# A change to a kernel

A Trainium2 kernel in Tile for eight cores. Each change is traced through the code before it is run; then its result is given, and at the end why.

## The inputs

From the reference program:

~~~python
kernel_name = 'mk_xattn_ffn_d1_seqx_r4_246e97'
~~~

The reference program's inputs, by name, type and shape, before any split over the cores:

~~~text
x: bfloat16 [2, 1024, 256]
ctx_1024: bfloat16 [2, 77, 256]
L0_xattn_Wq: bfloat16 [256, 256]
L0_xattn_bq: bfloat16 [256]
L0_xattn_Wk: bfloat16 [256, 256]
L0_xattn_bk: bfloat16 [256]
L0_ffn_Wr: bfloat16 [256, 8]
L0_ffn_W1: bfloat16 [8, 256, 1024]
L0_ffn_b1: bfloat16 [8, 1024]
L0_ffn_W2: bfloat16 [8, 1024, 256]
L0_ffn_b2: bfloat16 [8, 256]
~~~

## The kernel

This version passes the check below.

~~~python
from concourse import mybir
import concourse.bass as bass
from concourse.libnrt import PhysicalAddress, logical_to_physical_core_id
from concourse.replica_groups import get_dma_mask_from_physical
BF = mybir.dt.bfloat16
F32 = mybir.dt.float32
I16 = mybir.dt.int16
I32 = mybir.dt.int32
U32 = mybir.dt.uint32
PE_, ACT_, DVE_ = mybir.EngineType.PE, mybir.EngineType.Activation, mybir.EngineType.DVE
ALU = mybir.AluOpType
ACTF = mybir.ActivationFunctionType
AX = mybir.AxisListType
NC8 = ("core_a", "core_b", "hbm")
L = 77
C = 56
E = 8
def input_shard_spec():
    return {"x": (None, NC8, None)}
def kernel(tc, ins, outs):
    nc = tc.nc
    x, ctx = ins["x"], ins["ctx_1024"]
    Wq, bq, Wk, bk = (ins["L0_xattn_" + n] for n in ("Wq", "bq", "Wk", "bk"))
    Wr, W1, b1, W2, b2 = (ins["L0_ffn_" + n] for n in ("Wr", "W1", "b1", "W2", "b2"))
    out = outs[0]
    V, S, G, T = nc.vector, nc.scalar, nc.gpsimd, nc.tensor
    groups = [list(range(8))]
    with (
        tc.sbuf_pool(name="sb", bufs=1) as sb,
        tc.psum_pool(name="psy", bufs=1) as psy,
        tc.psum_pool(name="ps", bufs=6) as ps,
    ):
        cnt = [0]
        def sbt(shape, dt, name):
            return sb.tile(shape, dt, name=name)
        def pst(shape, dt=F32):
            cnt[0] += 1
            return ps.tile(shape, dt, tag="ps", name=f"ps{cnt[0]}")
        def scopy(o, i):
            S.activation(o, i, ACTF.Copy)
        ms = tc.manual_schedule()
        ms.__enter__()
        xt = sbt([128, 2, 256], BF, "xt")
        ct = sbt([L, 2, 256], BF, "ct")
        wq = sbt([128, 2, 256], BF, "wq")
        wk = sbt([128, 2, 256], BF, "wk")
        wr = sbt([128, 2, 8], BF, "wr")
        rqk = sbt([4, 128], BF, "rqk")
        rb1 = sbt([64, 128], BF, "rb1")
        b2r = sbt([8, 256], BF, "b2r")
        w1 = sbt([128, E, 2, 1024], BF, "w1")
        w2 = sbt([128, E, 8, 256], BF, "w2")
        nc.sync.dma_start(out=xt[:], in_=x.rearrange("b t d -> t b d"))
        nc.scalar.dma_start(out=wk[:], in_=Wk.rearrange("(k p) d -> p k d", p=128))
        nc.sync.dma_start(out=wq[:], in_=Wq.rearrange("(k p) d -> p k d", p=128))
        nc.scalar.dma_start(out=ct[:], in_=ctx.rearrange("b t d -> t b d"))
        nc.sync.dma_start(out=rqk[0:2, :], in_=bq.rearrange("(k p) -> k p", p=128))
        nc.scalar.dma_start(out=rqk[2:4, :], in_=bk.rearrange("(k p) -> k p", p=128))
        for e in range(E):
            nc.sync.dma_start(out=w1[:, e], in_=W1[e].rearrange("(k p) f -> p k f", p=128))
            nc.sync.dma_start(out=w2[:, e], in_=W2[e].rearrange("(k p) d -> p k d", p=128))
            if e == 1:
                nc.sync.dma_start(out=b2r[:], in_=b2[:, :])
        pid = nc.sync.partition_id()
        ident = sbt([128, 128], BF, "ident")
        ones = sbt([128, 128], BF, "ones")
        zeros = sbt([128, 128], BF, "zeros")
        pw = sbt([128, 2], F32, "pw")
        mean_w = sbt([128, 128], BF, "mean_w")
        eights = sbt([128, 128], BF, "eights")
        w8f = sbt([128, 8], F32, "w8f")
        w8r = sbt([1, 8], BF, "w8r")
        upper8 = sbt([128, 128], BF, "upper8")
        slot = sbt([128, E, C], I16, "slot")
        wrc = sbt([128, 2, 8], F32, "wrc")
        wrh = sbt([128, 2, 2, 9], BF, "wrh")
        V.memset(ones[:], 1.0)
        V.memset(zeros[:], 0.0)
        V.memset(pw[:], -0.5)
        V.memset(mean_w[:], 1.0 / 256)
        V.memset(eights[:], 8.0)
        V.memset(wrh[:, 0, :, 8:9], -1.0 / 256)
        V.memset(wrh[:, 1, :, 8:9], 0.0)
        G.affine_select(out=ident[:], in_=ones[:], compare_op=ALU.is_equal, fill=0.0,
                        base=0, pattern=[[-1, 128]], channel_multiplier=1)
        nc.gpsimd.dma_start(out=wr[:], in_=Wr.rearrange("(k p) e -> p k e", p=128))
        nc.gpsimd.dma_start(out=rb1[:], in_=b1.rearrange("e (k p) -> (e k) p", p=128))
        G.iota(w8f[:], pattern=[[-1, 8]], base=8, channel_multiplier=0,
               allow_small_or_imprecise_dtypes=True)
        G.tensor_copy(w8r[:], w8f[0:1, :])
        G.affine_select(out=upper8[:], in_=eights[:], compare_op=ALU.is_gt, fill=0.0,
                        base=0, pattern=[[1, 128]], channel_multiplier=-1)
        def warm(n):
            pw_ = pst([128, 64])
            for _ in range(n):
                T.matmul(pw_[:], ones[:], ones[:, 0:64], start=True, stop=True)
        fall = [sbt([128, 8, 256], BF, f"fall{b}") for b in range(2)]
        st = sbt([128, 2, 6], F32, "st")
        mv = sbt([128, 2, 2], F32, "mv")
        ve = sbt([128, 2], F32, "ve")
        r1 = sbt([128, 2], F32, "r1")
        xn = sbt([128, 2, 256], BF, "xn")
        xT = sbt([128, 2, 2, 128], BF, "xT")
        A = sbt([128, 2, 256], BF, "A")
        ctxT = sbt([128, 2, 2, L], BF, "ctxT")
        bqk = sbt([128, 4], BF, "bqk")
        b1c = sbt([128, 64], BF, "b1c")
        uv = sbt([128, 4], F32, "uv")
        vb = sbt([128, 2, 128], BF, "vb")
        M = sbt([128, 2, 2, L], BF, "M")
        xnT = sbt([128, 2, 2, 128], BF, "xnT")
        warm(36)
        for b in range(2):
            V.bn_stats(st[:, b], xt[:, b])
        for b in range(2):
            V.bn_aggr(mv[:, b], st[:, b])
        V.tensor_scalar(ve[:], mv[:, :, 1], 1e-5, None, ALU.add)
        G.tensor_tensor(r1[:], ve[:], pw[:], ALU.pow)
        px = pst([128, 2, 2, 128], BF)
        for b in range(2):
            for k in range(2):
                T.transpose(px[:, b, k, :], xt[:, b, k * 128:(k + 1) * 128], ident[:])
        scopy(xT[:], px[:])
        warm(10)
        pas = [None, None]
        for m in (1, 0):
            pas[m] = pst([128, 256])
            for k in range(2):
                T.matmul(pas[m][:], wk[:, k, m * 128:(m + 1) * 128], wq[:, k, :], start=(k == 0), stop=(k == 1))
        V.tensor_scalar(A[:, 1, :], pas[1][:], 1.0 / 32, None, ALU.mult)
        S.activation(A[:, 0, :], pas[0][:], ACTF.Copy, scale=1.0 / 32)
        pr = pst([128, 4], BF)
        T.transpose(pr[:], rqk[:], ident[:4, :4])
        pc = pst([128, 2, 2, L + 1], BF)
        for k in range(2):
            for b in range(2):
                T.transpose(pc[:, k, b, 0:L], ct[:, b, k * 128:(k + 1) * 128], ident[:L, :L])
        scopy(ctxT[:], pc[:, :, :, 0:L])
        pwr = pst([128, 8])
        for k in range(2):
            T.matmul(pwr[:], mean_w[:], wr[:, k, :], start=(k == 0), stop=(k == 1))
        V.tensor_copy(bqk[:], pr[:])
        puv = pst([128, 4])
        for m in range(2):
            for k in range(2):
                T.matmul(puv[:, m:m + 1], wk[:, k, m * 128:(m + 1) * 128], bqk[:, k:k + 1], start=(k == 0), stop=(k == 1))
        for m in range(2):
            for k in range(2):
                T.matmul(puv[:, 2 + m:3 + m], wq[:, k, m * 128:(m + 1) * 128], bqk[:, 2 + k:3 + k], start=(k == 0), stop=(k == 1))
        G.tensor_scalar(xn[:, 1], xt[:, 1], mv[:, 1, 0:1], r1[:, 1:2], ALU.subtract, ALU.mult)
        V.tensor_scalar(xn[:, 0], xt[:, 0], mv[:, 0, 0:1], r1[:, 0:1], ALU.subtract, ALU.mult)
        V.tensor_scalar(uv[:], puv[:], 1.0 / 32, None, ALU.mult)
        V.tensor_tensor(wrc[:], wr[:], pwr[:].unsqueeze(1).to_broadcast([128, 2, 8]), ALU.subtract)
        V.tensor_copy(wrh[:, 0, :, 0:8], wrc[:])
        V.tensor_tensor(wrh[:, 1, :, 0:8], wrc[:], wrh[:, 0, :, 0:8], ALU.subtract)
        G.tensor_copy(vb[:], uv[:, 0:2].unsqueeze(2).to_broadcast([128, 2, 128]))
        warm(4)
        pxn = pst([128, 2, 2, 128], BF)
        for k in range(2):
            T.transpose(pxn[:, 0, k, :], xn[:, 0, k * 128:(k + 1) * 128], ident[:])
        pm = pst([128, 2, 2, L])
        for m in range(2):
            for k in range(2):
                T.matmul(pm[:, m, :, :], A[:, k, m * 128:(m + 1) * 128], ctxT[:, k, :, :], start=(k == 0), stop=(k == 1))
        for k in range(2):
            T.transpose(pxn[:, 1, k, :], xn[:, 1, k * 128:(k + 1) * 128], ident[:])
        S.activation(M[:, 0], pm[:, 0], ACTF.Identity, bias=uv[:, 2:3])
        S.activation(M[:, 1], pm[:, 1], ACTF.Identity, bias=uv[:, 3:4])
        V.tensor_copy(xnT[:], pxn[:])
        G.iota(slot[:], pattern=[[-1, E], [8, C]], base=8, channel_multiplier=0)
        g = sbt([L, 2, 2, 9], BF, "g")
        pg = pst([L, 2, 9])
        for b in range(2):
            for i in range(4):
                k, h_ = i // 2, i % 2
                T.matmul(pg[:, b, :], ctxT[:, k, b, :], wrh[:, h_, k, :], start=(i == 0), stop=(i == 3))
        warm(6)
        psc = pst([128, 2, L])
        for b in range(2):
            for k in range(2):
                T.matmul(psc[:, b], xnT[:, b, k, :], M[:, k, b, :], start=(k == 0), stop=False)
            for k in range(2):
                T.matmul(psc[:, b], vb[:, k, :], ctxT[:, k, b, :], start=False, stop=(k == 1))
        nmx = sbt([128, 2], F32, "nmx")
        Pe = sbt([128, 2, L], F32, "Pe")
        P = sbt([128, 2, L], BF, "P")
        sm = sbt([128, 2], F32, "sm")
        rs = sbt([128, 2], F32, "rs")
        PT = sbt([L, 2, 128], BF, "PT")
        V.tensor_copy(g[:, 0], pg[:])
        V.tensor_reduce(nmx[:], psc[:], AX.X, ALU.max, negate=True)
        V.tensor_tensor(g[:, 1], pg[:], g[:, 0], ALU.subtract)
        for b in range(2):
            S.activation(Pe[:, b], psc[:, b], ACTF.Exp, bias=nmx[:, b:b + 1], accum_out=sm[:, b:b + 1])
        pys = [psy.tile([128, 256], F32, name=f"py{b}") for b in range(2)]
        for b in range(2):
            T.matmul(pys[b][:], ident[:], xt[:, b], start=True, stop=False, skip_group_check=True)
        plg = pst([128, 2, 9])
        T.matmul(plg[:], zeros[:], ones[:, 0:18], start=True, stop=False, skip_group_check=True)
        for b in range(2):
            for i in range(4):
                k, h_ = i // 2, i % 2
                T.matmul(plg[:, b], xT[:, b, k, :], wrh[:, h_, k, :], start=False, stop=False, skip_group_check=True)
        warm(18)
        V.reciprocal(rs[:], sm[:])
        V.tensor_tensor(P[:], Pe[:], rs[:].unsqueeze(2).to_broadcast([128, 2, L]), ALU.mult)
        ppt = pst([L, 2, 128], BF)
        for b in range(2):
            T.transpose(ppt[:, b], P[:, b], ident[:])
        V.tensor_copy(PT[:], ppt[:])
        warm(6)
        for b in range(2):
            for h_ in range(2):
                T.matmul(plg[:, b], PT[:, b], g[:, h_, b, :], start=False, stop=(h_ == 1), skip_group_check=True)
        for b in range(2):
            T.matmul(pys[b][:], PT[:, b], ct[:, b, :], start=False, stop=False, skip_group_check=True)
        warm(20)
        lm = sbt([128, 2], F32, "lm")
        ew = sbt([128, 2, 8], F32, "ew")
        code = sbt([128, 2], F32, "code")
        oh = sbt([128, 2, 8], BF, "oh")
        ohr = sbt([128, 2, 8], F32, "ohr")
        pos = sbt([128, 2], F32, "pos")
        nmu = sbt([128, 2], F32, "nmu")
        mu = sbt([128, 2], F32, "mu")
        nmr = sbt([128, 1], F32, "nmr")
        lg = sbt([128, 2, 8], F32, "lg")
        sq = sbt([128, 256], F32, "sq")
        ssq = sbt([128, 2], F32, "ssq")
        ve2 = sbt([128, 2], F32, "ve2")
        r2 = sbt([128, 2], F32, "r2")
        h = sbt([128, 2, 256], BF, "h")
        nb2 = sbt([128, 2], F32, "nb2")
        el = sbt([128, 2, 8], F32, "el")
        pe = sbt([128, 2], F32, "pe")
        pmx = sbt([128, 2], F32, "pmx")
        ohg = sbt([128, 2, 8], BF, "ohg")
        Sm = sbt([128, 2, E, C], BF, "Sm")
        Sg = sbt([128, 2, E, C], BF, "Sg")
        V.tensor_copy(nmu[:], plg[:, :, 8])
        V.tensor_reduce(lm[:], plg[:, :, 0:8], AX.X, ALU.max)
        for b in range(2):
            S.activation(sq[:], pys[b][:], ACTF.Square, bias=nmu[:, b:b + 1], accum_out=ssq[:, b:b + 1])
        for b in range(2):
            V.scalar_tensor_tensor(ew[:, b], plg[:, b, 0:8], lm[:, b:b + 1], w8f[:], ALU.is_equal, ALU.mult)
        V.tensor_reduce(code[:], ew[:], AX.X, ALU.max)
        V.tensor_tensor(oh[:], w8f[:].unsqueeze(1).to_broadcast([128, 2, 8]),
                        code[:].unsqueeze(2).to_broadcast([128, 2, 8]), ALU.is_equal)
        V.tensor_scalar(mu[:], nmu[:], -1.0, None, ALU.mult)
        V.tensor_copy(lg[:], plg[:, :, 0:8])
        V.tensor_scalar(ve2[:], ssq[:], 1.0 / 256, 1e-5, ALU.mult, ALU.add)
        G.tensor_tensor(r2[:], ve2[:], pw[:], ALU.pow)
        prk = pst([128, 2, 8])
        T.matmul(prk[:], zeros[:], ones[:, 0:16], start=True, stop=False, skip_group_check=True)
        for b in range(2):
            T.matmul(prk[:, b], ones[0:1, :], w8r[:], start=False, stop=False, skip_group_check=True)
        T.matmul(prk[:, 1], eights[:], oh[:, 0], start=False, stop=False, skip_group_check=True)
        for b in range(2):
            T.matmul(prk[:, b], upper8[:], oh[:, b], start=False, stop=True, skip_group_check=True)
        warm(16)
        prb = pst([128, 64], BF)
        T.transpose(prb[:], rb1[:], ident[:64, :64])
        pcnt = pst([128, 8])
        for b in range(2):
            T.matmul(pcnt[:], ones[:], oh[:, b], start=(b == 0), stop=(b == 1))
        warm(24)
        for b in range(2):
            V.tensor_tensor_reduce(ohr[:, b], oh[:, b], prk[:, b], 1.0, 0.0, ALU.mult, ALU.add, pos[:, b:b + 1])
        for b in range(2):
            V.tensor_scalar(Sm[:, b], slot[:], pos[:, b:b + 1], None, ALU.is_equal)
        V.tensor_tensor(nmr[:], nmu[:, 1:2], r2[:, 1:2], ALU.mult)
        S.activation(h[:, 1], pys[1][:], ACTF.Identity, bias=nmr[:], scale=r2[:, 1:2])
        V.tensor_scalar(h[:, 0], pys[0][:], mu[:, 0:1], r2[:, 0:1], ALU.subtract, ALU.mult)
        V.scalar_tensor_tensor(nb2[:], lm[:], -1.0, r2[:], ALU.mult, ALU.mult)
        for b in range(2):
            S.activation(el[:, b], lg[:, b], ACTF.Exp, bias=nb2[:, b:b + 1], scale=r2[:, b:b + 1],
                         accum_out=pe[:, b:b + 1])
        V.tensor_copy(b1c[:], prb[:])
        hs = sbt([128, 2, E, C], BF, "hs")
        pds = {}
        for hf in range(2):
            for k in range(2):
                pd = pst([128, 4, C])
                pds[hf, k] = pd
                for b in range(2):
                    T.matmul(pd[:], h[:, b, k * 128:(k + 1) * 128], Sm[:, b, hf * 4:hf * 4 + 4, :],
                             start=(b == 0), stop=(b == 1))
        for k in range(2):
            V.tensor_copy(hs[:, k, 0:4, :], pds[0, k][:])
        STs = sbt([C, E, 2, 128], BF, "STs")
        ohT = sbt([8, 2, 128], BF, "ohT")
        def build_st(j):
            pt_ = pst([C, 2, 2, 128], BF)
            for i in range(2):
                for b in range(2):
                    T.transpose(pt_[:, i, b, :], Sg[:, b, 2 * j + i, :], ident[:])
            V.tensor_copy(STs[:, 2 * j:2 * j + 2], pt_[:])
        def b2_prep():
            po_ = pst([8, 2, 128], BF)
            for b in range(2):
                T.transpose(po_[:, b, :], ohg[:, b], ident[:])
            V.tensor_copy(ohT[:], po_[:])
        def b2_term():
            for b in range(2):
                T.matmul(pys[b][:], ohT[:, b, :], b2r[:], start=False, stop=False, skip_group_check=True)
        gls = {}
        osb = {}
        def mm1(e):
            gl = sb.tile([128, 8, C], BF, tag="gl", bufs=3, name=f"gl{e}")
            gls[e] = gl
            for hf in range(2):
                p1 = pst([128, 4, C])
                for j in range(4):
                    ft = hf * 4 + j
                    for k in range(2):
                        T.matmul(p1[:, j], w1[:, e, k, ft * 128:(ft + 1) * 128], hs[:, k, e, :],
                                 start=(k == 0), stop=(k == 1))
                z = sb.tile([128, 4, C], BF, tag="z", bufs=4, name=f"z{e}{hf}")
                V.tensor_tensor(z[:], p1[:], b1c[:, e * 8 + hf * 4:e * 8 + hf * 4 + 4].unsqueeze(2).to_broadcast([128, 4, C]), ALU.add)
                S.activation(gl[:, hf * 4:hf * 4 + 4], z[:], ACTF.Gelu)
        def mm2(e):
            p2 = pst([C, 256])
            for ft in range(8):
                T.matmul(p2[:], gls[e][:, ft], w2[:, e, ft, :], start=(ft == 0), stop=(ft == 7))
            o = sb.tile([C, 256], BF, tag="o", bufs=4, name=f"o{e}")
            osb[e] = o
            scopy(o[:], p2[:])
        def comb(e):
            for b in range(2):
                T.matmul(pys[b][:], STs[:, e, b, :], osb[e][:], start=False, stop=(e == E - 1),
                         skip_group_check=True)
        key = sbt([128, 8], F32, "key")
        m8 = sbt([128, 8], F32, "m8")
        i8 = sbt([128, 8], U32, "i8")
        ef = sbt([128, 2], F32, "ef")
        kB = sbt([128, 1], F32, "kB")
        sel = sbt([128, 1], F32, "sel")
        dif = sbt([128, 1], F32, "dif")
        ovd = sbt([128, 2], F32, "ovd")
        ovi = sbt([128, 2], I32, "ovi")
        ovn = sbt([128, 2], I32, "ovn")
        mm1(0)
        V.scalar_tensor_tensor(key[:], pcnt[:], 8.0, w8f[:], ALU.mult, ALU.add)
        V.reciprocal(pmx[:], pe[:])
        for k in range(2):
            V.tensor_copy(hs[:, k, 4:8, :], pds[1, k][:])
        mm1(1)
        for b in range(2):
            V.tensor_scalar(ohg[:, b], oh[:, b], pmx[:, b:b + 1], None, ALU.mult)
            V.tensor_scalar(Sg[:, b], slot[:], pos[:, b:b + 1], pmx[:, b:b + 1], ALU.is_equal, ALU.mult)
        V.max(m8[:], key[:])
        V.max_index(i8[:], m8[:], key[:])
        V.tensor_copy(ef[:], i8[:, 0:2])
        V.tensor_scalar(kB[:], m8[:, 0:1], float(8 * C), None, ALU.subtract)
        V.tensor_tensor(sel[:], kB[:], m8[:, 1:2], ALU.is_gt)
        V.tensor_scalar(ovd[:], ef[:], float(8 * C), None, ALU.subtract)
        V.scalar_tensor_tensor(dif[:], ovd[:, 0:1], float(8 * C), ovd[:, 1:2], ALU.subtract, ALU.subtract)
        V.scalar_tensor_tensor(ovd[:, 1:2], dif[:], sel[:, 0:1], ovd[:, 1:2], ALU.mult, ALU.add)
        V.tensor_tensor(dif[:], ef[:, 0:1], ef[:, 1:2], ALU.subtract)
        V.tensor_copy(ovi[:, 0:1], i8[:, 0:1])
        V.scalar_tensor_tensor(ovi[:, 1:2], dif[:], sel[:, 0:1], ef[:, 1:2], ALU.mult, ALU.add)
        V.tensor_copy(ovn[:, 0:1], m8[:, 0:1])
        V.tensor_tensor(ovn[:, 1:2], kB[:], m8[:, 1:2], ALU.max)
        mm2(0)
        mm1(2)
        mm2(1)
        build_st(0)
        mm1(3)
        b2_prep()
        mm2(2)
        comb(0)
        for e in range(3, E):
            if e + 1 < E:
                mm1(e + 1)
            if e < 6:
                build_st(e - 2)
            if e == 5:
                b2_term()
            mm2(e)
            comb(e - 2)
        comb(E - 2)
        comb(E - 1)
        def overflow(w):
            e = nc.values_load(ovi[0:1, w:w + 1], engines=[PE_, DVE_], min_val=0, max_val=E - 1,
                               skip_runtime_bounds_check_because="an index from max_index over 8 experts")
            pw_ = sb.tile([128, 2], F32, name=f"ov_pos{w}")
            V.tensor_scalar(pw_[:], pos[:], ovd[:, w:w + 1], None, ALU.add)
            s2 = sb.tile([128, 2, C], BF, name=f"ov_s{w}")
            g2 = sb.tile([128, 2, C], BF, name=f"ov_g{w}")
            for b in range(2):
                V.tensor_scalar(s2[:, b], slot[:, 0], pw_[:, b:b + 1], None, ALU.is_equal)
                V.tensor_scalar(g2[:, b], slot[:, 0], pw_[:, b:b + 1], pmx[:, b:b + 1], ALU.is_equal, ALU.mult)
            b1e = sb.tile([128, 8], BF, name=f"ov_b{w}")
            V.tensor_copy(b1e[:], b1c[:].rearrange("p (e f) -> p e f", e=E)[:, bass.ds(e, 1), :].rearrange("p o f -> p (o f)"))
            pd = pst([128, 2, C])
            for k in range(2):
                for b in range(2):
                    T.matmul(pd[:, k], h[:, b, k * 128:(k + 1) * 128], s2[:, b], start=(b == 0), stop=(b == 1))
            hs2 = sb.tile([128, 2, C], BF, name=f"ov_h{w}")
            V.tensor_copy(hs2[:], pd[:])
            pt_ = pst([C, 2, 128], BF)
            for b in range(2):
                T.transpose(pt_[:, b, :], g2[:, b], ident[:])
            st2 = sb.tile([C, 2, 128], BF, name=f"ov_st{w}")
            V.tensor_copy(st2[:], pt_[:])
            gl2 = sb.tile([128, 8, C], BF, name=f"ov_gl{w}")
            z2 = sb.tile([128, 8, C], BF, name=f"ov_z{w}")
            for hf in range(2):
                p1 = pst([128, 4, C])
                for j in range(4):
                    ft = hf * 4 + j
                    for k in range(2):
                        T.matmul(p1[:, j], w1[:, bass.ds(e, 1), k, ft * 128:(ft + 1) * 128].rearrange("p o f -> p (o f)"),
                                 hs2[:, k], start=(k == 0), stop=(k == 1))
                V.tensor_tensor(z2[:, hf * 4:hf * 4 + 4], p1[:],
                                b1e[:, hf * 4:hf * 4 + 4].unsqueeze(2).to_broadcast([128, 4, C]), ALU.add)
                S.activation(gl2[:, hf * 4:hf * 4 + 4], z2[:, hf * 4:hf * 4 + 4], ACTF.Gelu)
            p2 = pst([C, 256])
            for ft in range(8):
                T.matmul(p2[:], gl2[:, ft], w2[:, bass.ds(e, 1), ft, :].rearrange("p o f -> p (o f)"),
                         start=(ft == 0), stop=(ft == 7))
            o2 = sb.tile([C, 256], BF, name=f"ov_o{w}")
            V.tensor_copy(o2[:], p2[:])
            for b in range(2):
                T.matmul(pys[b][:], st2[:, b, :], o2[:], start=False, stop=True, skip_group_check=True)
        why = "a token count"
        n0 = nc.values_load(ovn[0:1, 0:1], engines=[PE_, ACT_, DVE_], min_val=0, max_val=4095,
                            skip_runtime_bounds_check_because=why)
        with tc.If(n0 > 8 * C + 8):
            overflow(0)
            n1 = nc.values_load(ovn[0:1, 1:2], engines=[PE_, ACT_, DVE_], min_val=0, max_val=4095,
                                skip_runtime_bounds_check_because=why)
            with tc.If(n1 > 8 * C + 8):
                overflow(1)
        fins = [sbt([128, 256], BF, f"fin{b}") for b in range(2)]
        V.tensor_copy(fins[0][:], pys[0][:])
        scopy(fins[1][:], pys[1][:])
        ms.__exit__(None, None, None)
        pieces = [(b, slice(q * 64, q * 64 + 64)) for b in range(2) for q in range(2)]
        with tc.collective(replica_groups=groups, shared_outs=[f[:] for f in fall], sems=4) as cc:
            for arm in tc.SwitchCoreId([mybir.EngineType.Pool], n=128):
                rank = arm.logical % 8
                phys = [logical_to_physical_core_id(arm.logical - rank + r, arm.node_id_4) for r in range(8)]
                root = PhysicalAddress.from_phys(phys[0], node_id=arm.pa.node_id)
                for i, (b, q) in enumerate(pieces):
                    cc.remote_dma(
                        fall[b][q, rank], fins[b][q, :], remote_sem=cc.sems[i], pid=root.pnc, routing_id=root.rid,
                        dma_engine_mask=get_dma_mask_from_physical(arm.pa.phys, root.phys))
                if rank == 0:
                    total = sum(get_dma_mask_from_physical(p, root.phys).bit_count() for p in phys)
                    for i, (b, q) in enumerate(pieces):
                        cc.wait_inc(cc.sems[i], total, acquire=[fall[b][q]])
        with tc.If(pid == 0):
            for b, q in pieces:
                nc.sync.dma_start(out=out[b].rearrange("(r t) d -> t r d", t=128)[q], in_=fall[b][q])
~~~

## The check

Each version is built for the chip and then run in the instruction-level simulator with its race detector on. The run must end, and the outputs must be finite and agree with the reference within bounds. A version can fail by a data race, a semaphore race, a deadlock, NaN or inf, wrong values, a read of memory that it has not written, or a refusal by the build. The simulator fills memory that was never written with NaN and refuses most reads of bytes that still belong to an earlier tile. Tile gives a tile its slot at its first write; tiles of one tag take their slots in the order in which the code first writes them, while other ready work may be reordered; a deadlock over slots is found when the kernel is built. The race detector takes semaphore waits and drains, with what follows from them, as order. Queue order serves between TensorE's matmuls and transposes, except in the row-tile case below; on another engine it does not order a compute instruction's write after an earlier compute instruction's read, whatever the distance. It also counts as data races, when nothing orders them, two engines on one PSUM bank and 32-partition quadrant, reads included; two matmuls from different row tiles of one tiling mode into one bank and quadrant; and two Pool instructions in which different Q7 cores both read or both write the same 16 partitions, the cores being counted from each operand's start partition. A wait on an engine's compute instruction covers its earlier compute instructions. Most reads of SBUF or PSUM bytes last written under another tensor's name are refused, padding included.

## Change 1, to the kernel above

~~~diff
--- before.py
+++ after.py
@@ -276,6 +276,34 @@
             S.activation(el[:, b], lg[:, b], ACTF.Exp, bias=nb2[:, b:b + 1], scale=r2[:, b:b + 1],
                          accum_out=pe[:, b:b + 1])
         V.tensor_copy(b1c[:], prb[:])
+        key = sbt([128, 8], F32, "key")
+        m8 = sbt([128, 8], F32, "m8")
+        i8 = sbt([128, 8], U32, "i8")
+        ef = sbt([128, 2], F32, "ef")
+        kB = sbt([128, 1], F32, "kB")
+        sel = sbt([128, 1], F32, "sel")
+        dif = sbt([128, 1], F32, "dif")
+        d2 = sbt([128, 1], F32, "d2")
+        mB = sbt([128, 1], F32, "mB")
+        ovd = sbt([128, 2], F32, "ovd")
+        ovi = sbt([128, 2], I32, "ovi")
+        ovn = sbt([128, 2], I32, "ovn")
+        V.scalar_tensor_tensor(key[:], pcnt[:], 8.0, w8f[:], ALU.mult, ALU.add)
+        V.max(m8[:], key[:])
+        V.max_index(i8[:], m8[:], key[:])
+        G.tensor_copy(ef[:], i8[:, 0:2])
+        V.tensor_scalar(kB[:], m8[:, 0:1], float(8 * C), None, ALU.subtract)
+        V.tensor_tensor(sel[:], kB[:], m8[:, 1:2], ALU.is_gt)
+        V.tensor_tensor(mB[:], kB[:], m8[:, 1:2], ALU.max)
+        G.tensor_scalar(ovd[:], ef[:], float(8 * C), None, ALU.subtract)
+        G.tensor_tensor(dif[:], ef[:, 0:1], ef[:, 1:2], ALU.subtract)
+        G.tensor_scalar(d2[:], dif[:], float(8 * C), sel[:, 0:1], ALU.subtract, ALU.mult)
+        G.tensor_scalar(dif[:], dif[:], sel[:, 0:1], None, ALU.mult)
+        G.tensor_tensor(ovd[:, 1:2], ovd[:, 1:2], d2[:], ALU.add)
+        G.tensor_tensor(ef[:, 1:2], ef[:, 1:2], dif[:], ALU.add)
+        G.tensor_copy(ovi[:], ef[:])
+        G.tensor_copy(ovn[:, 0:1], m8[:, 0:1])
+        G.tensor_copy(ovn[:, 1:2], mB[:])
         hs = sbt([128, 2, E, C], BF, "hs")
         pds = {}
         for hf in range(2):
@@ -329,18 +357,7 @@
             for b in range(2):
                 T.matmul(pys[b][:], STs[:, e, b, :], osb[e][:], start=False, stop=(e == E - 1),
                          skip_group_check=True)
-        key = sbt([128, 8], F32, "key")
-        m8 = sbt([128, 8], F32, "m8")
-        i8 = sbt([128, 8], U32, "i8")
-        ef = sbt([128, 2], F32, "ef")
-        kB = sbt([128, 1], F32, "kB")
-        sel = sbt([128, 1], F32, "sel")
-        dif = sbt([128, 1], F32, "dif")
-        ovd = sbt([128, 2], F32, "ovd")
-        ovi = sbt([128, 2], I32, "ovi")
-        ovn = sbt([128, 2], I32, "ovn")
         mm1(0)
-        V.scalar_tensor_tensor(key[:], pcnt[:], 8.0, w8f[:], ALU.mult, ALU.add)
         V.reciprocal(pmx[:], pe[:])
         for k in range(2):
             V.tensor_copy(hs[:, k, 4:8, :], pds[1, k][:])
@@ -348,19 +365,6 @@
         for b in range(2):
             V.tensor_scalar(ohg[:, b], oh[:, b], pmx[:, b:b + 1], None, ALU.mult)
             V.tensor_scalar(Sg[:, b], slot[:], pos[:, b:b + 1], pmx[:, b:b + 1], ALU.is_equal, ALU.mult)
-        V.max(m8[:], key[:])
-        V.max_index(i8[:], m8[:], key[:])
-        V.tensor_copy(ef[:], i8[:, 0:2])
-        V.tensor_scalar(kB[:], m8[:, 0:1], float(8 * C), None, ALU.subtract)
-        V.tensor_tensor(sel[:], kB[:], m8[:, 1:2], ALU.is_gt)
-        V.tensor_scalar(ovd[:], ef[:], float(8 * C), None, ALU.subtract)
-        V.scalar_tensor_tensor(dif[:], ovd[:, 0:1], float(8 * C), ovd[:, 1:2], ALU.subtract, ALU.subtract)
-        V.scalar_tensor_tensor(ovd[:, 1:2], dif[:], sel[:, 0:1], ovd[:, 1:2], ALU.mult, ALU.add)
-        V.tensor_tensor(dif[:], ef[:, 0:1], ef[:, 1:2], ALU.subtract)
-        V.tensor_copy(ovi[:, 0:1], i8[:, 0:1])
-        V.scalar_tensor_tensor(ovi[:, 1:2], dif[:], sel[:, 0:1], ef[:, 1:2], ALU.mult, ALU.add)
-        V.tensor_copy(ovn[:, 0:1], m8[:, 0:1])
-        V.tensor_tensor(ovn[:, 1:2], kB[:], m8[:, 1:2], ALU.max)
         mm2(0)
         mm1(2)
         mm2(1)
@@ -376,10 +380,15 @@
                 build_st(e - 2)
             if e == 5:
                 b2_term()
-            mm2(e)
+            if e + 1 < E:
+                mm2(e)
             comb(e - 2)
-        comb(E - 2)
-        comb(E - 1)
+        p2 = pst([C, 256])
+        for ft in range(8):
+            T.matmul(p2[:], gls[E - 1][:, ft], w2[:, E - 1, ft, :], start=(ft == 0), stop=(ft == 7))
+            if ft == 3:
+                comb(E - 2)
+        ov_ps = [pst([128, 2, C]), pst([C, 2, 128], BF), pst([128, 4, C]), pst([128, 4, C]), pst([C, 256])]
         def overflow(w):
             e = nc.values_load(ovi[0:1, w:w + 1], engines=[PE_, DVE_], min_val=0, max_val=E - 1,
                                skip_runtime_bounds_check_because="an index from max_index over 8 experts")
@@ -392,13 +401,13 @@
                 V.tensor_scalar(g2[:, b], slot[:, 0], pw_[:, b:b + 1], pmx[:, b:b + 1], ALU.is_equal, ALU.mult)
             b1e = sb.tile([128, 8], BF, name=f"ov_b{w}")
             V.tensor_copy(b1e[:], b1c[:].rearrange("p (e f) -> p e f", e=E)[:, bass.ds(e, 1), :].rearrange("p o f -> p (o f)"))
-            pd = pst([128, 2, C])
+            pd = ov_ps[0]
             for k in range(2):
                 for b in range(2):
                     T.matmul(pd[:, k], h[:, b, k * 128:(k + 1) * 128], s2[:, b], start=(b == 0), stop=(b == 1))
             hs2 = sb.tile([128, 2, C], BF, name=f"ov_h{w}")
             V.tensor_copy(hs2[:], pd[:])
-            pt_ = pst([C, 2, 128], BF)
+            pt_ = ov_ps[1]
             for b in range(2):
                 T.transpose(pt_[:, b, :], g2[:, b], ident[:])
             st2 = sb.tile([C, 2, 128], BF, name=f"ov_st{w}")
@@ -406,7 +415,7 @@
             gl2 = sb.tile([128, 8, C], BF, name=f"ov_gl{w}")
             z2 = sb.tile([128, 8, C], BF, name=f"ov_z{w}")
             for hf in range(2):
-                p1 = pst([128, 4, C])
+                p1 = ov_ps[2 + hf]
                 for j in range(4):
                     ft = hf * 4 + j
                     for k in range(2):
@@ -415,7 +424,7 @@
                 V.tensor_tensor(z2[:, hf * 4:hf * 4 + 4], p1[:],
                                 b1e[:, hf * 4:hf * 4 + 4].unsqueeze(2).to_broadcast([128, 4, C]), ALU.add)
                 S.activation(gl2[:, hf * 4:hf * 4 + 4], z2[:, hf * 4:hf * 4 + 4], ACTF.Gelu)
-            p2 = pst([C, 256])
+            p2 = ov_ps[4]
             for ft in range(8):
                 T.matmul(p2[:], gl2[:, ft], w2[:, bass.ds(e, 1), ft, :].rearrange("p o f -> p (o f)"),
                          start=(ft == 0), stop=(ft == 7))
@@ -432,6 +441,9 @@
                                 skip_runtime_bounds_check_because=why)
             with tc.If(n1 > 8 * C + 8):
                 overflow(1)
+        osb[E - 1] = sbt([C, 256], BF, "o_last")
+        scopy(osb[E - 1][:], p2[:])
+        comb(E - 1)
         fins = [sbt([128, 256], BF, f"fin{b}") for b in range(2)]
         V.tensor_copy(fins[0][:], pys[0][:])
         scopy(fins[1][:], pys[1][:])
~~~

### Trace

1. The hunks, in order.
 - Hunk 1 moves the overflow bookkeeping (`key`, `m8`, `i8`, `ef`, `kB`, `sel`, `dif`, `ovd`, `ovi`, `ovn`) to just after `V.tensor_copy(b1c[:], prb[:])`. It adds `d2` and `mB`, each [128,1] F32, and moves ten operations to Pool.
 - Hunks 2 and 3 delete the old copies of that bookkeeping.
 - Hunk 4 skips `mm2(7)`, writes its eight matmuls inline into a `ps` tile `p2` with `comb(6)` after ft = 3, and requests five `ps` tiles as `ov_ps`.
 - Hunks 5 to 7 make `overflow` use `ov_ps[0..4]` in place of fresh tiles.
 - Hunk 8 evacuates `p2` into `o_last` after the `If` and runs `comb(7)` there.

2. Arithmetic of the bookkeeping. Let a = ef0, b = ef1, and 8C = 448.
 - Old: `ovd0 = a-448`. With sel = 1, `dif = (a-448)-448-(b-448) = a-b-448`, so `ovd1 = b-448+a-b-448 = a-896`. With sel = 0 it is b-448.
 - New: `ovd = (a-448, b-448)`, `dif = a-b`, `d2 = (a-b-448)*sel`, then `ovd1 += d2`, giving a-896 or b-448. These are equal.
 - Index: the new `dif = (a-b)*sel` followed by `ef[:, 1:2] += dif` gives a or b, as before.
 - Does any line read `ef` after it changed? `ovd` and the first `dif` are written before the in-place add, and `G.tensor_copy(ovi[:], ef[:])` wants the changed value. All values are small integers, exact in fp32, so the int32 conversions lose nothing.
 - `ovn[:, 1:2]` is a copy of `mB = max(kB, m8[1])`, the same value as before.

3. Operand legality on Pool. The Trainium skill's PSUM page says that GpSimd cannot touch PSUM. Which added line reads PSUM? Of the bookkeeping lines only `V.scalar_tensor_tensor(key[:], pcnt[:], 8.0, w8f[:], ...)`, on VectorE, with one PSUM tensor. Every G line names SBUF tiles: `i8`, `ef`, `ovd`, `dif`, `d2`, `sel`, `m8`, `mB`. The pointer scalar `sel[:, 0:1]` is F32 [128,1], and its companion in the `d2` line is an immediate. Operators are add, subtract and mult. The U32-to-F32 and F32-to-I32 copies are plain one-input copies. No refusal shows here.

4. Order on Pool. The Trainium skill's GPSIMD page warns that consecutive Pool instructions are no barrier between Q7 cores. Here every operand starts at partition 0 and covers 128 partitions, so core k reads and writes only partitions 16k to 16k+15 throughout, and no two cores share partitions.
 - Same-core reuse: `d2` reads `dif`, then `G.tensor_scalar(dif[:], dif[:], ...)` rewrites it; `dif` and `ovd` read `ef`, then `ef[:, 1:2]` is rewritten. Queue order does not serve for a write after a read, so a wait is needed.
 - These are ordinary accesses to tiles outside any critical section, so Tile traces RAW, WAR and WAW on them and emits the semaphores. `ms` fixes the schedule, and no printed line sets a semaphore by hand in this block.

5. Order between VectorE and Pool. Pool needs `i8`, `sel`, `m8` and `mB` from VectorE. Does VectorE wait for Pool in the block? `kB`, `sel` and `mB` read only `m8` and `kB`, both written by V; `w8f` was finished far earlier. So the waits go one way, and no cycle forms. Pool has no later work before the collective that PE or ACT needs, apart from `ovi`, `ovd` and `ovn`.

6. The early `key` and PSUM slots. `pcnt` is written by PE before `warm(24)`, thus before `pds`. VectorE reads `prk`, then `prb`, then `pcnt`, all written earlier in PE order. PE's `pds` tiles need slots freed by those reads, and V reaches them without needing any `pds` tile first. Releasing `pcnt` earlier loosens the rotation. The four `pds` tiles still precede `mm1(0)`; `pds[0,k]` are read at once and `pds[1,k]` after `mm1(0)`. At worst `pds[1,0]`, `pds[1,1]` and two `p1` tiles are live: four of six slots.

7. Who still reads the removed positions? `pmx` is unchanged, and `Sg` and `ohg` need it, `Sg` also `pos`. All bookkeeping names have one definition, before `overflow` closes over them. The two added small tiles and the 512-byte `o_last` are negligible beside `w1` and `w2`, 32 KiB per partition each.

8. The tail loop by hand.
 - e = 3: `mm1(4)`, `build_st(1)`, `mm2(3)`, `comb(1)`.
 - e = 5: `mm1(6)`, `build_st(3)`, `b2_term`, `mm2(5)`, `comb(3)`.
 - e = 6: `mm1(7)`, `mm2(6)`, `comb(4)`.
 - e = 7: no `mm2`, then `comb(5)`.
 - Inline: ft 0..3 into `p2`, `comb(6)`, then ft 4..7.

 `comb(6)` reads `osb[6]`, set by `mm2(6)`, and `STs[:, 6]`, set by `build_st(3)`. `comb(7)` runs after `osb[E - 1]` is assigned. Each expert is combined once.

9. Accumulation flags. Does `comb(6)` in the middle of the `p2` group clear its written bits? It writes `pys`, in another pool and so other banks, with `start=False`. The `p2` group has start at ft 0 and stop at ft 7. `overflow` writes `pys` with `stop=True` before `comb(7)`; the PSUM page says the last flag has no effect on hardware, and `comb(7)` has `start=False`, so it adds. All these writes of `pys` carry `skip_group_check=True`.

10. Slots around the `If`. Pool `ps` has six slots. `p2` is live from before the `If` until `scopy(osb[E - 1][:], p2[:])`. `overflow` needs five more: 1 + 5 = 6. Could a tile from before hold one? `mm1(7)`'s two tiles are read by V's add, `mm2(6)`'s by ACT's copy; none of these waits for anything in the `If`, so all five come free. If fresh tiles had been used, a second overflow would have needed rotation; here it reuses the same five tiles, and no `ps` tile is requested afterwards. No slot cycle closes.

11. Reuse of `ov_ps` across the two overflows. Overflow 0 writes `ov_ps[0]`, V copies it to `hs2`; overflow 1 writes it again on PE. That is a traced WAR on one tile. Each read covers bytes written in that pass: `pd[:, 0..1]`, `pt_[:, 0..1]`, `p1[:, 0..3]`, `p2[:]`. First matmuls carry `start=True`. The name `p2` inside `overflow` is local, so the outer `p2` that the last `scopy` reads is not rebound.

12. Could a skipped branch leave an order missing? `ovn`, the last Pool write, is loaded on PE, ACT and DVE before the `If`, and it comes after `ovd` and `ovi` on Pool, so the wait covers those. After the `If`, ACT reads `p2`, whose producer is outside the branch. `fins` read `pys` after `comb(7)`. A tile first written in the outer block and rewritten in the inner one is a new shape for this kernel; the printed lines give no reason for a refusal.

13. Weighing. Arithmetic, legality, slots and order all close. The riskiest new access is the first write of `ov_ps` in the branch while `p2` is held, closed by the count 1 + 5 = 6 and by `ov_ps = [...]` being shared by both overflows. The remaining doubt is the handling of those tiles across nested blocks. The forecast is a pass.

Verdict before the run: it passes the check (chance of passing: 84 in 100).

### Result

The version passed the check.

## Why change 1 passed

A near version deadlocked:

~~~text
concourse.bass_interp.DeadlockException: Deadlock detected!
Tile ps59_907 (needed by I-892, BassTileConditionalBlock from kernel.py::437) is waiting for a slot of tag 'ps' of pool 'ps' (bufs=6); only 1 of that tag's slots is held (by ps58_876), but this control-flow block can't start until as many are free as its body uses.
If the tiles on a line above must be live at the same time, raise bufs= for their tag or give some of them another tag.
Core 0, ins I-1026, InstActivation from kernel.py::40 deadlocked waiting for instruction I-892, BassTileConditionalBlock from kernel.py::437 to start in instruction I-1026
[cut]
~~~

From that version to this one:

~~~diff
--- before.py
+++ after.py
@@ -389,4 +389,5 @@
             if ft == 3:
                 comb(E - 2)
+        ov_ps = [pst([128, 2, C]), pst([C, 2, 128], BF), pst([128, 4, C]), pst([128, 4, C]), pst([C, 256])]
         def overflow(w):
             e = nc.values_load(ovi[0:1, w:w + 1], engines=[PE_, DVE_], min_val=0, max_val=E - 1,
@@ -401,5 +402,5 @@
             b1e = sb.tile([128, 8], BF, name=f"ov_b{w}")
             V.tensor_copy(b1e[:], b1c[:].rearrange("p (e f) -> p e f", e=E)[:, bass.ds(e, 1), :].rearrange("p o f -> p (o f)"))
-            pd = pst([128, 2, C])
+            pd = ov_ps[0]
             for k in range(2):
                 for b in range(2):
@@ -407,5 +408,5 @@
             hs2 = sb.tile([128, 2, C], BF, name=f"ov_h{w}")
             V.tensor_copy(hs2[:], pd[:])
-            pt_ = pst([C, 2, 128], BF)
+            pt_ = ov_ps[1]
             for b in range(2):
                 T.transpose(pt_[:, b, :], g2[:, b], ident[:])
@@ -415,5 +416,5 @@
             z2 = sb.tile([128, 8, C], BF, name=f"ov_z{w}")
             for hf in range(2):
-                p1 = pst([128, 4, C])
+                p1 = ov_ps[2 + hf]
                 for j in range(4):
                     ft = hf * 4 + j
@@ -424,5 +425,5 @@
                                 b1e[:, hf * 4:hf * 4 + 4].unsqueeze(2).to_broadcast([128, 4, C]), ALU.add)
                 S.activation(gl2[:, hf * 4:hf * 4 + 4], z2[:, hf * 4:hf * 4 + 4], ACTF.Gelu)
-            p2 = pst([C, 256])
+            p2 = ov_ps[4]
             for ft in range(8):
                 T.matmul(p2[:], gl2[:, ft], w2[:, bass.ds(e, 1), ft, :].rearrange("p o f -> p (o f)"),
~~~

The delicate place is the `If`. The outer `p2` holds one of the six slots of tag `ps` from before the branch until `scopy(osb[E - 1][:], p2[:])` after it.

The near version made the overflow tiles inside `overflow` with `pst(...)`. Counting the printed calls, one pass makes five (`pd`, `pt_`, two `p1`, `p2`), so both passes make ten under a tag with `bufs=6`. The message states the rule: the control-flow block cannot start until as many slots are free as its body uses. Only one slot was held, yet the block still waited. The holder is the outer `p2`: counting the `pst` calls, `warm` included, it is the 58th and so is named `ps58`. It is released only by the activation after the block, and the message has such an activation waiting for that block. So the body's need exceeded the five free slots, which under a tag of six slots means all six; its ten tiles rotate over them.

`ov_ps = [...]`, made once, gives both passes the same five tiles. Five plus the held one is six, so the block can start. The reuse between passes is an ordinary write after read that Tile orders. The bookkeeping moved to Pool keeps its values: a-896 or b-448 for the second offset, a or b for the index.

On a chip. No chip run of this version is shown, and a pass in the simulator leaves that open.

The trace in hindsight. The forecast was right. Step 10 decided it, with 1 + 5 = 6 and the same five tiles for both overflows. Its words "a second overflow would have needed rotation" named the right place but not the rule that the whole block waits for its slots at entry; that rule comes from the message.

Step 7 is right in "two added small tiles and the 512-byte `o_last` are negligible beside `w1` and `w2`, 32 KiB per partition each": `w1` is 8 x 2 x 1024 x 2 = 32 KiB and `w2` 8 x 8 x 256 x 2 = 32 KiB, so those numbers hold and the step stands. Step 6 is false in "four of six slots": before VectorE reads `pds[1, k]`, nothing printed holds PE back from `mm1(1)`, whose matmuls need only `hs[:, k, 1, :]`, so its two `p1` tiles can be live as well, six of six. Those reads wait for no `ps` tile beyond these six, so the step's conclusion stands.

The result settles the doubt in steps 12 and 13 about outer tiles first written inside nested blocks.

To carry over. When a tile that the block body does not use is kept live across a conditional block and released after it, add its slots to those the whole block body uses under that tag, all nested passes included, and compare the sum with `bufs`.
